# Softmax denominators of the attention epilogue moved from ScalarE Ln/Exp to VectorE block transposes and a 16-wide reciprocal

A Trainium2 kernel in raw Bass for eight cores, reviewed for correctness before it was run.

## The reference

~~~python
import numpy as np
import jax
import jax.numpy as jnp
def _softmax(x, axis=-1):
    return jax.nn.softmax(x, axis=axis)
def _gelu(x):
    return jax.nn.gelu(x, approximate=True)
def _silu(x):
    return jax.nn.silu(x)
def _sigmoid(x):
    return jax.nn.sigmoid(x)
def _layernorm(x, axis=-1, eps=1e-5):
    m = jnp.mean(x, axis=axis, keepdims=True)
    v = jnp.var(x, axis=axis, keepdims=True)
    return (x - m) / jnp.sqrt(v + eps)
def _scatter_add(tgt, idx, src, axis=0):
    return tgt.at[idx].add(src)
def _segment_sum(src, seg, n):
    return jax.ops.segment_sum(src, seg, n)
kernel_name = 'mk_seq_preln_d1_jaxref_1024_676e24'
def setup_inputs(seed: int = 0):
    np.random.seed(seed)
    _w = jnp.asarray
    def _L0_attn_setup():
        import jax, jax.numpy as jnp
        import numpy as np
        key = jax.random.key(seed)
        k1, k2, k3 = jax.random.split(key, 3)
        B, S, D, N = (2, 2048, 1024, 16)
        H = D // N
        x = jax.random.normal(k1, (B, S, D), dtype=jnp.float32)
        W_qkv = jax.random.normal(k2, (N, D, 3 * H), dtype=jnp.float32) / np.sqrt(D).astype(np.float32)
        W_out = jax.random.normal(k3, (N, H, D), dtype=jnp.float32) / np.sqrt(D).astype(np.float32)
        return {'x': x, 'W_qkv': W_qkv, 'W_out': W_out}
    _L0_attn_in = _L0_attn_setup()
    def _L0_ffn_setup():
        import jax, jax.numpy as jnp
        import numpy as np
        B, S, D = (4, 2048, 1024)
        N_EXPERTS, EXPERT_SIZE = (16, 256)
        WIDTH = N_EXPERTS * EXPERT_SIZE
        key = jax.random.key(seed)
        k_x, k_w1, k_w2, k_g = jax.random.split(key, 4)
        x = jax.random.normal(k_x, (B, S, D), dtype=jnp.float32)
        w1 = jax.random.normal(k_w1, (D, WIDTH), dtype=jnp.float32) / np.sqrt(D).astype(np.float32)
        b1 = jnp.zeros((WIDTH,), dtype=jnp.float32)
        w2 = jax.random.normal(k_w2, (WIDTH, D), dtype=jnp.float32) / np.sqrt(WIDTH).astype(np.float32)
        b2 = jnp.zeros((D,), dtype=jnp.float32)
        return {'x': x, 'w1': w1, 'b1': b1, 'w2': w2, 'b2': b2}
    _L0_ffn_in = _L0_ffn_setup()
    _d = {
        "L0_attn_x": _L0_attn_in["x"],
        "L0_attn_W_qkv": _L0_attn_in["W_qkv"],
        "L0_attn_W_out": _L0_attn_in["W_out"],
        "L0_ffn_w1": _L0_ffn_in["w1"],
        "L0_ffn_b1": _L0_ffn_in["b1"],
        "L0_ffn_w2": _L0_ffn_in["w2"],
        "L0_ffn_b2": _L0_ffn_in["b2"],
    }
    _x0 = _d["L0_attn_x"]
    _d["L0_attn_x"] = jax.random.normal(jax.random.fold_in(jax.random.key(seed), 1), (8, 2048, 1024), dtype=_x0.dtype)
    del _x0
    return _d
def reference(L0_attn_x, L0_attn_W_qkv, L0_attn_W_out, L0_ffn_w1, L0_ffn_b1, L0_ffn_w2, L0_ffn_b2):
    def _L0_attn_ref(x, W_qkv, W_out):
        import jax, jax.numpy as jnp
        import numpy as np
        B, S, D = x.shape
        head_dim = W_qkv.shape[-1] // 3
        qkv = jnp.einsum('bsd,ndh->bnsh', x, W_qkv)
        q, k, v = jnp.split(qkv, 3, axis=-1)
        scale = jnp.asarray(1.0 / np.sqrt(head_dim), dtype=x.dtype)
        attn = jnp.einsum('bnqh,bnkh->bnqk', q, k) * scale
        mask = jnp.asarray(-10000000000.0, dtype=x.dtype) * (1.0 - jnp.tril(jnp.ones((S, S), dtype=x.dtype)))
        attn = jax.nn.softmax(attn + mask, axis=-1)
        out = jnp.einsum('bnqk,bnkh->bnqh', attn, v)
        out = out.reshape(B, -1, S)
        return jnp.einsum('bds,nhd->bsd', out, W_out)
    def _L0_ffn_ref(x, w1, b1, w2, b2):
        import jax, jax.numpy as jnp
        import numpy as np
        B, S, D = (4, 2048, 1024)
        N_EXPERTS, EXPERT_SIZE = (16, 256)
        WIDTH = N_EXPERTS * EXPERT_SIZE
        h = jax.nn.relu(jnp.einsum('bsd,dw->bsw', x, w1) + b1)
        return jnp.einsum('bsw,wd->bsd', h, w2) + b2
    x = L0_attn_x
    x = x + _L0_attn_ref(_layernorm(x, axis=-1), L0_attn_W_qkv, L0_attn_W_out)
    x = x + _L0_ffn_ref(_layernorm(x, axis=-1), L0_ffn_w1, L0_ffn_b1, L0_ffn_w2, L0_ffn_b2)
    return x
~~~

## The kernel before

This version passed the check below.

~~~python
import numpy as np
from contextlib import ExitStack
import concourse.bass as bass
import concourse.mybir as mybir
from concourse.bass_utils import run_bass_kernel_spmd
F32 = mybir.dt.float32
BF16 = mybir.dt.bfloat16
AF = mybir.ActivationFunctionType
ALU = mybir.AluOpType
AP = bass.AP
S = 2048
D = 1024
NH = 16
HD = 64
NPAIR = NH // 2
TC = 16
DC = 8
W1N = 4096
NWW = 32
TF = 512
NG = S // TF
EPS = 1e-5
NEG = -1e10
STEPS = [(qb, j) for qb in range(4) for j in range(4 * qb + 4)]
NST = len(STEPS)
NSTEP = NPAIR * NST
FILL = [8 if j == 0 else 0 if j == 4 * qb + 3 else 1 for qb, j in STEPS]
def step_cols(n):
    pair, si = divmod(n, NST)
    qb, j = STEPS[si]
    qlo = max(128 * j, 512 * qb)
    return pair, qb, j, qlo, 512 * (qb + 1) - qlo, qlo - 512 * qb
def is_last(n):
    qb, j = STEPS[n % NST]
    return j == 4 * qb + 3
def build_program():
    nc = bass.Bass("TRN2", target_bir_lowering=False)
    x_d = nc.dram_tensor("x", [S, D], F32, kind="ExternalInput")
    wqk_d = nc.dram_tensor("wqk", [NPAIR, 128, DC * 256], F32, kind="ExternalInput")
    wv_d = nc.dram_tensor("wv", [2, 128, DC * 512], F32, kind="ExternalInput")
    wout_d = nc.dram_tensor("wout", [NH, HD, D], F32, kind="ExternalInput")
    w1_d = nc.dram_tensor("w1", [D, W1N], F32, kind="ExternalInput")
    b1_d = nc.dram_tensor("b1", [128, NWW], F32, kind="ExternalInput")
    w2_d = nc.dram_tensor("w2", [W1N, D], F32, kind="ExternalInput")
    b2_d = nc.dram_tensor("b2", [1, D], F32, kind="ExternalInput")
    identf_d = nc.dram_tensor("identf", [128, 128], F32, kind="ExternalInput")
    maskd_d = nc.dram_tensor("maskd", [128, 128], F32, kind="ExternalInput")
    y_d = nc.dram_tensor("y", [S, D], F32, kind="ExternalOutput")
    w1b_d = nc.dram_tensor("w1b", [8, 128, DC * 512], BF16, kind="Internal")
    w2b_d = nc.dram_tensor("w2b", [128, NWW * D], BF16, kind="Internal")
    with ExitStack() as ctx:
        def sb(name, shape, dt):
            return ctx.enter_context(nc.sbuf_tensor(name, shape, dt))
        def sem(name):
            return ctx.enter_context(nc.semaphore(name))
        x_sb = sb("x_sb", [128, TC, D], F32)
        lnf_sb = sb("lnf_sb", [128, DC, S], BF16)
        wstage = sb("wstage", [128, 8, 1024], BF16)
        identb = sb("identb_sb", [128, 128], BF16)
        maskd = sb("maskd_sb", [128, 128], BF16)
        b1c_sb = sb("b1c_sb", [128, NWW], F32)
        ones_sb = sb("ones_sb", [128, 128], BF16)
        with nc.sbuf_tensor("wqk0_sb", [128, DC * 256], BF16) as wqk0_sb:
            pass
        b2_sb = sb("b2_sb", [128, D], F32)
        WBp_sb = sb("WBp_sb", [128, NPAIR, HD], F32)
        with nc.sbuf_tensor("lntm_sb", [128, 4, D], BF16) as lntm_sb:
            pass
        osc_sb = sb("osc_sb", [128, 2, 1024], F32)
        bst_sb = sb("bst_sb", [128, 2, 12], F32)
        bag_sb = sb("bag_sb", [128, 16, 2], F32)
        rsd_sb = sb("rsd_sb", [128, 16, 2], F32)
        cst_sb = sb("cst_sb", [128, 1], F32)
        actx = ExitStack()
        def asb(name, shape, dt):
            return actx.enter_context(nc.sbuf_tensor(name, shape, dt))
        v_all = asb("v_all", [128, TC, NPAIR, 192], BF16)
        qpair = asb("qpair", [128, 2, S], BF16)
        with nc.sbuf_tensor("k0_sb", [128, S], BF16):
            with nc.sbuf_tensor("wout_sb", [128, DC, D], BF16) as wout_sb:
                pass
        kpair = asb("kpair", [128, 2, S], BF16)
        p_sb = asb("p_sb", [128, 3, 1024], BF16)
        rec_sb = asb("rec_sb", [128, 512], F32)
        t_sb = asb("t_sb", [128, TC, 128], BF16)
        actx.close()
        w2hi_sb = sb("w2hi_sb", [128, 16, D], BF16)
        h1_sb = sb("h1_sb", [128, NWW, TF], BF16)
        lnf2_sb = sb("lnf2_sb", [128, 2, DC, TF], BF16)
        with nc.psum_tensor([128, 8, 1024], BF16) as arenab:
            pass
        arena = ctx.enter_context(nc.psum_tensor([128, 8, 512], F32))
        AR = 8 * 512
        def bankap(b, n=512, row0=0, rows=128):
            return AP(arena, row0 * AR + b * 512, [[AR, rows], [1, n]])
        def w2ap(ww, col):
            if ww < 16:
                return AP(lnf_sb, ww * D + col, [[16 * D, 128], [1, 512]])
            return AP(w2hi_sb, (ww - 16) * D + col, [[16 * D, 128], [1, 512]])
        def slotap(s, dims):
            return AP(wstage, s * 1024, [[8 * 1024, 128]] + dims)
        x_in = [sem(f"x_in{c}") for c in range(TC)]
        cst_in, mask_in, b1_in = sem("cst_in"), sem("mask_in"), sem("b1_in")
        wout_in = [sem(f"wout_in{i}") for i in range(4)]
        wv_in = [sem(f"wv_in{i}") for i in range(2)]
        wqk0_in = sem("wqk0_in")
        wqk_in = [sem(f"wqk_in{i}") for i in range(4)]
        w1_cast, w2_cast = sem("w1_cast"), sem("w2_cast")
        w1b_in = [sem(f"w1b_in{i}") for i in range(2)]
        w2b_in = [sem(f"w2b_in{i}") for i in range(4)]
        b2_in, y_out = sem("b2_in"), sem("y_out")
        pe_wb, pe_tp, pe_v, pe_qk = sem("pe_wb"), sem("pe_tp"), sem("pe_v"), sem("pe_qk")
        pe_s, pe_pv = sem("pe_s"), sem("pe_pv")
        pe_f1, pe_f2 = sem("pe_f1"), sem("pe_f2")
        act_rstd, act_lnf, act_v = sem("act_rstd"), sem("act_lnf"), sem("act_v")
        act_p, act_rec = sem("act_p"), sem("act_rec")
        dve_init, dve_wb, dve_st = sem("dve_init"), sem("dve_wb"), sem("dve_st")
        dve_ln, dve_qk = sem("dve_ln"), sem("dve_qk")
        dve_oc, dve_t = sem("dve_oc"), sem("dve_t")
        dve_h1, dve_y = sem("dve_h1"), sem("dve_y")
        pool_b2, pool_ones = sem("pool_b2"), sem("pool_ones")
        def sync(e):
            for c in range(TC):
                e.dma_start(
                    x_sb[:, c, :], AP(x_d, c * 128 * D, [[D, 128], [1, D]])
                ).then_inc(x_in[c], 16)
            e.dma_start(b1c_sb[:, :], b1_d.ap()).then_inc(b1_in, 16)
            def w1_load(n):
                e.dma_start(
                    slotap(4 * (n % 2), [[1, DC * 512]]),
                    AP(w1b_d, (n % 8) * 128 * DC * 512, [[DC * 512, 128], [1, DC * 512]]),
                ).then_inc(w1b_in[n % 2], 16)
            e.wait_ge(w1_cast, 16 * 8)
            for n in range(2):
                e.wait_ge(pe_qk, 56 + 8 * n)
                w1_load(n)
            e.wait_ge(w2_cast, 16 * 8)
            for i in range(4):
                if i == 2:
                    e.wait_ge(pe_pv, NSTEP)
                buf = lnf_sb if i < 2 else w2hi_sb
                e.dma_start(
                    AP(buf, (i % 2) * 8 * D, [[16 * D, 128], [1, 8 * D]]),
                    AP(w2b_d, i * 8 * D, [[NWW * D, 128], [1, 8 * D]]),
                ).then_inc(w2b_in[i], 16)
            for g in range(NG):
                for n in range(8 * g + 2, min(8 * g + 10, 8 * NG)):
                    e.wait_ge(pe_f1, 4 * (n - 2) + 4)
                    w1_load(n)
                for i in range(8 * g, 8 * g + 8):
                    e.wait_ge(dve_y, i + 1)
                    e.dma_start(
                        AP(y_d, (i // 2) * 128 * D + 512 * (i % 2), [[D, 128], [1, 512]]),
                        x_sb[:, i // 2, 512 * (i % 2):512 * (i % 2) + 512],
                    ).then_inc(y_out, 16)
            e.wait_ge(b1_in, 16)
            for c in range(TC):
                e.wait_ge(x_in[c], 16)
            for i in range(4):
                e.wait_ge(w2b_in[i], 16)
            for i in range(2):
                e.wait_ge(w1b_in[i], 16 * 16)
            e.wait_ge(y_out, 16 * 8 * NG)
        def gpsimd(e):
            e.dma_start(identb[:, :], identf_d.ap()).then_inc(cst_in, 16)
            e.dma_start(maskd[:, :], maskd_d.ap()).then_inc(mask_in, 16)
            e.dma_start(
                wqk0_sb[:, :], AP(wqk_d, 0, [[DC * 256, 128], [1, DC * 256]])
            ).then_inc(wqk0_in, 16)
            for h in range(2):
                if h == 1:
                    e.wait_ge(x_in[11], 16)
                e.dma_start(
                    slotap(4 * h, [[1, DC * 512]]),
                    AP(wv_d, h * 128 * DC * 512, [[DC * 512, 128], [1, DC * 512]]),
                ).then_inc(wv_in[h], 16)
            e.wait_ge(x_in[TC - 1], 16)
            for k in range(4):
                e.dma_start(
                    wout_sb[:, 2 * k:2 * k + 2, :],
                    AP(wout_d, k * 256 * D, [[D, 128], [128 * D, 2], [1, D]]),
                ).then_inc(wout_in[k], 16)
            e.memset(
                AP(v_all, 64, [[TC * NPAIR * 192, 128], [192, TC * NPAIR], [1, 64]]), 1.0
            ).then_inc(pool_ones)
            for n in range(1, NPAIR):
                if n <= 4:
                    e.wait_ge(pe_v, TC if n <= 2 else 2 * TC)
                else:
                    e.wait_ge(pe_qk, 8 * (n - 4) + 8)
                e.dma_start(
                    slotap(2 * ((n - 1) % 4), [[1, DC * 256]]),
                    AP(wqk_d, n * 128 * DC * 256, [[DC * 256, 128], [1, DC * 256]]),
                ).then_inc(wqk_in[(n - 1) % 4], 16)
                if n == 4:
                    e.dma_start(b2_sb[:, :], AP(b2_d, 0, [[0, 128], [1, D]])).then_inc(b2_in, 16)
                if n >= 4:
                    for k in range(2 * n - 8, 2 * n - 6):
                        e.dma_start(
                            AP(w1b_d, k * 128 * DC * 512, [[DC * 512, 128], [512, DC], [1, 512]]),
                            AP(w1_d, 512 * k, [[W1N, 128], [128 * W1N, DC], [1, 512]]),
                        ).then_inc(w1_cast, 16)
                        e.dma_start(
                            AP(w2b_d, 4 * k * D, [[NWW * D, 128], [D, 4], [1, D]]),
                            AP(w2_d, 4 * k * 128 * D, [[D, 128], [128 * D, 4], [1, D]]),
                        ).then_inc(w2_cast, 16)
            e.wait_ge(b2_in, 16)
            for c in range(TC):
                e.wait_ge(dve_ln, TC + c + 1)
                e.tensor_add(x_sb[:, c, :], x_sb[:, c, :], b2_sb[:, :]).then_inc(pool_b2)
            e.wait_ge(cst_in, 16)
            e.wait_ge(mask_in, 16)
            e.wait_ge(w1_cast, 16 * 8)
            e.wait_ge(w2_cast, 16 * 8)
            for i in range(4):
                e.wait_ge(wout_in[i], 16)
            e.wait_ge(wqk0_in, 16)
            for i in range(2):
                e.wait_ge(wv_in[i], 16)
            for i in range(4):
                e.wait_ge(wqk_in[i], 32 if i < 3 else 16)
        def tensor(e):
            def transposes(buf, bank):
                for dc in range(DC):
                    mm = e.transpose(
                        AP(arenab, bank * 1024 + dc * 128, [[2 * AR, 128], [1, 128]]),
                        lntm_sb[:, buf, dc * 128:(dc + 1) * 128], identb[:, :])
                mm.then_inc(pe_tp)
            def ln1_transposes(c):
                e.wait_ge(dve_ln, c + 1)
                if c >= 2:
                    e.wait_ge(act_lnf, c - 1)
                transposes(c % 4, c % 2)
            def v_half(u):
                h, c = divmod(u, TC)
                if c == 0:
                    e.wait_ge(wv_in[h], 16)
                if u >= 4:
                    e.wait_ge(act_v, u - 3)
                for dc in range(DC):
                    mm = e.matmul(
                        bankap(2 + u % 4),
                        lnf_sb[:, dc, c * 128:(c + 1) * 128],
                        AP(wstage, 4 * h * 1024 + dc * 512, [[8 * 1024, 128], [1, 512]]),
                        start=(dc == 0), stop=(dc == DC - 1),
                        skip_group_check=True)
                mm.then_inc(pe_v)
            def qk(pair, m):
                ch, dc = divmod(m, DC)
                g, isk, done = ch // 2, ch % 2, 8 * pair + ch
                if pair == 0 and m == 0:
                    e.wait_ge(wqk0_in, 16)
                elif m == 0:
                    e.wait_ge(wqk_in[(pair - 1) % 4], 16 * ((pair - 1) // 4 + 1))
                if pair == 0 and dc == 0:
                    e.wait_ge(act_lnf, 4 * g + 4)
                if dc == 0 and done >= 2:
                    e.wait_ge(dve_qk, done - 1)
                mm = e.matmul(
                    bankap(6 + isk),
                    wqk0_sb[:, dc * 256 + isk * 128:dc * 256 + isk * 128 + 128]
                    if pair == 0 else
                    AP(wstage, ((pair - 1) % 4) * 2048 + dc * 256 + isk * 128,
                       [[8 * 1024, 128], [1, 128]]),
                    lnf_sb[:, dc, g * 512:(g + 1) * 512],
                    start=(dc == 0), stop=(dc == DC - 1), skip_group_check=True)
                if dc == DC - 1:
                    mm.then_inc(pe_qk)
            def score(n):
                pair, qb, j, qlo, w, off = step_cols(n)
                pr, bank = pair % 2, 2 * (n % 2)
                if j == 0:
                    e.wait_ge(dve_qk, 8 * pair + 2 * qb + 2)
                for h in range(2):
                    mm = e.matmul(
                        AP(arena, (bank + h) * 512 + off, [[AR, 128], [1, w]]),
                        kpair[h * 64:(h + 1) * 64, pr, j * 128:(j + 1) * 128],
                        qpair[h * 64:(h + 1) * 64, pr, qlo:qlo + w],
                        start=True, stop=True, skip_group_check=True)
                if qlo == 128 * j:
                    if n == 0:
                        e.wait_ge(mask_in, 16)
                    for h in range(2):
                        mm = e.matmul(
                            AP(arena, (bank + h) * 512 + off, [[AR, 128], [1, 128]]),
                            maskd[:, :], identb[:, :],
                            start=False, stop=True, skip_group_check=True)
                mm.then_inc(pe_s)
            def pv(n):
                pair, qb, j, _, w, off = step_cols(n)
                for h in range(2):
                    mm = e.matmul(
                        AP(arena, (4 + h) * 512 + off, [[AR, 128], [1, w]]),
                        v_all[:, j, pair, 64 * h:64 * h + 128],
                        AP(p_sb, (n % 3) * 1024 + h * 512, [[3 * 1024, 128], [1, w]]),
                        start=(j == 0), stop=(j == 4 * qb + 3), skip_group_check=True)
                mm.then_inc(pe_pv)
            e.wait_ge(cst_in, 16)
            for c in range(4):
                ln1_transposes(c)
            for g in range(4):
                for m in range(16 * g, 16 * g + 16):
                    qk(0, m)
                for t in range(4):
                    v_half(4 * g + t)
                    if g < 3 and t in (1, 2):
                        ln1_transposes(4 * g + 2 * t + 2)
                        ln1_transposes(4 * g + 2 * t + 3)
            e.wait_ge(dve_init, 1)
            for c in range(TC):
                if c == 12:
                    e.wait_ge(act_lnf, TC)
                    for kc in range(DC):
                        if kc % 2 == 0:
                            e.wait_ge(wout_in[kc // 2], 16)
                        for h in range(2):
                            mm = e.matmul(
                                bankap(h), ones_sb[:, 0:128],
                                wout_sb[:, kc, h * 512:(h + 1) * 512],
                                start=(kc == 0), stop=(kc == DC - 1), skip_group_check=True)
                    mm.then_inc(pe_wb)
                if c == TC - 1:
                    e.wait_ge(dve_wb, 1)
                    score(0)
                v_half(TC + c)
            e.wait_ge(act_v, 2 * TC - 2)
            score(1)
            e.wait_ge(act_v, 2 * TC)
            e.wait_ge(pool_ones, 1)
            for n in range(NSTEP):
                pair, qb, j, _, _, _ = step_cols(n)
                m = sum(FILL[:n % NST])
                fill = range(m, m + FILL[n % NST]) if pair + 1 < NPAIR else ()
                e.wait_ge(act_p, n + 1)
                if n + 2 < NSTEP:
                    score(n + 2)
                if j == 0:
                    for m in fill:
                        qk(pair + 1, m)
                    if n > 0:
                        e.wait_ge(dve_oc, 2 * (4 * pair + qb))
                pv(n)
                if j > 0:
                    for m in fill:
                        qk(pair + 1, m)
            e.wait_ge(dve_oc, 8 * NPAIR)
            for t in range(4):
                e.wait_ge(dve_ln, TC + t + 1)
                transposes(t, 4 + t)
            for g in range(NG):
                e.wait_ge(act_lnf, TC + 4 * g + 4)
                for ww in range(NWW):
                    n = NWW * g + ww
                    if ww % 4 == 0:
                        e.wait_ge(w1b_in[(n // 4) % 2], 16 * (n // 8 + 1))
                    if n >= 4:
                        e.wait_ge(dve_h1, n - 3)
                    for dc in range(DC):
                        mm = e.matmul(
                            bankap(ww % 4, TF),
                            AP(wstage, 4 * ((n // 4) % 2) * 1024 + dc * 512 + (ww % 4) * 128,
                               [[8 * 1024, 128], [1, 128]]),
                            lnf2_sb[:, g % 2, dc, :],
                            start=(dc == 0), stop=(dc == DC - 1), skip_group_check=True)
                    mm.then_inc(pe_f1)
                    if g + 1 < NG and ww in (16, 18, 20, 22):
                        t = (ww - 16) // 2
                        e.wait_ge(dve_ln, TC + 4 * (g + 1) + t + 1)
                        if t >= 2:
                            e.wait_ge(act_lnf, TC + 4 * (g + 1) + t - 1)
                        transposes(t, 4 + t % 2)
                for i in range(8 * g, 8 * g + 8):
                    c2, dh = (i // 2) % 4, i % 2
                    if i >= 2:
                        e.wait_ge(dve_y, i - 1)
                    for ww in range(NWW):
                        if i == 0 and ww % 8 == 0:
                            e.wait_ge(w2b_in[ww // 8], 16)
                        if i == 8 * g and ww >= 28:
                            e.wait_ge(dve_h1, NWW * g + ww + 1)
                        mm = e.matmul(
                            bankap(6 + dh), h1_sb[:, ww, 128 * c2:128 * c2 + 128],
                            w2ap(ww, 512 * dh),
                            start=(ww == 0), stop=(ww == NWW - 1), skip_group_check=True)
                    mm.then_inc(pe_f2)
        def scalar(e):
            def rstd(k, i0, n, st):
                e.wait_ge(dve_st, st)
                e.activation(
                    AP(rsd_sb, i0 * 2, [[32, 128], [2, n]]),
                    AP(bag_sb, i0 * 2 + 1, [[32, 128], [2, n]]),
                    AF.Ln, bias=cst_sb[:, 0:1])
                e.drain()
                e.activation(
                    AP(rsd_sb, i0 * 2 + 1, [[32, 128], [2, n]]),
                    AP(rsd_sb, i0 * 2, [[32, 128], [2, n]]),
                    AF.Exp, scale=-0.5).then_inc(act_rstd)
            def lnf_evict(idx, dst, bank):
                e.wait_ge(pe_tp, idx + 1)
                e.activation(
                    dst, AP(arenab, bank * 1024, [[2 * AR, 128], [128, 8], [1, 128]]),
                    AF.Identity).then_inc(act_lnf)
            def ln1_evict(c):
                lnf_evict(c, lnf_sb[:, :, c * 128:c * 128 + 128], c % 2)
            def v_evict(u):
                h, c = divmod(u, TC)
                e.wait_ge(pe_v, u + 1)
                e.activation(
                    AP(v_all, c * NPAIR * 192 + 4 * h * 192,
                       [[TC * NPAIR * 192, 128], [192, 4], [128, 2], [1, HD]]),
                    AP(arena, (2 + u % 4) * 512, [[AR, 128], [128, 4], [64, 2], [1, HD]]),
                    AF.Identity).then_inc(act_v)
            e.wait_ge(dve_init, 2)
            for i in range(2):
                rstd(i, 2 * i, 2, 2 * i + 2)
                ln1_evict(2 * i)
                ln1_evict(2 * i + 1)
            for g in range(4):
                for i in range(2):
                    if g < 3:
                        c = 4 * g + 4 + 2 * i
                        rstd(c // 2, c, 2, c + 2)
                    v_evict(4 * g + 2 * i)
                    if g < 3 and i == 1:
                        ln1_evict(c - 2)
                        ln1_evict(c - 1)
                    v_evict(4 * g + 2 * i + 1)
                if g < 3:
                    ln1_evict(c)
                    ln1_evict(c + 1)
            for c in range(TC):
                v_evict(TC + c)
            def reciprocal(ep):
                e.wait_ge(dve_oc, 2 * ep + 2)
                if ep >= 1:
                    e.wait_ge(dve_t, ep)
                e.activation(rec_sb[0:64, :], osc_sb[64:128, ep % 2, 0:512], AF.Ln)
                e.activation(rec_sb[64:128, :], osc_sb[0:64, ep % 2, 512:1024], AF.Ln)
                e.drain()
                e.activation(rec_sb[:, :], rec_sb[:, :], AF.Exp, scale=-1.0).then_inc(act_rec)
            ep = 0
            for n in range(NSTEP):
                _, _, _, _, w, off = step_cols(n)
                e.wait_ge(pe_s, n + 1)
                if n >= 3:
                    e.wait_ge(pe_pv, n - 2)
                e.activation(
                    AP(p_sb, (n % 3) * 1024, [[3 * 1024, 128], [512, 2], [1, w]]),
                    AP(arena, 2 * (n % 2) * 512 + off, [[AR, 128], [512, 2], [1, w]]),
                    AF.Exp, scale=0.125).then_inc(act_p)
                if n >= 3 and is_last(n - 3):
                    reciprocal(ep)
                    ep += 1
            reciprocal(ep)
            for g in range(NG):
                rstd(8 + g, 4 * (g % 2), 4, TC + 4 * g + 4)
                for t in range(4):
                    lnf_evict(
                        TC + 4 * g + t, lnf2_sb[:, g % 2, :, t * 128:t * 128 + 128],
                        4 + t if g == 0 else 4 + t % 2)
        def vector(e):
            def stats(src, idx):
                pb = idx % 2
                e.drain()
                e.bn_stats(bst_sb[:, pb, 0:6], x_sb[:, src, 0:512])
                e.bn_stats(bst_sb[:, pb, 6:12], x_sb[:, src, 512:1024])
                e.drain()
                e.bn_aggr(bag_sb[:, idx, :], bst_sb[:, pb, :]).then_inc(dve_st)
            def normalize(k, src, idx, buf, used):
                if used > 0:
                    e.wait_ge(pe_tp, used)
                e.drain()
                e.wait_ge(act_rstd, k + 1)
                e.tensor_scalar(
                    lntm_sb[:, buf, :], x_sb[:, src, :],
                    bag_sb[:, idx, 0:1], rsd_sb[:, idx, 1:2],
                    op0=ALU.subtract, op1=ALU.mult).then_inc(dve_ln)
            def qk_evict(pair, ch):
                dst = kpair if ch % 2 else qpair
                g = ch // 2
                e.wait_ge(pe_qk, 8 * pair + ch + 1)
                e.tensor_copy(
                    dst[:, pair % 2, g * 512:(g + 1) * 512], bankap(6 + ch % 2)
                ).then_inc(dve_qk)
            def o_copy(n):
                pair, qb, _, _, _, _ = step_cols(n)
                ep = 4 * pair + qb
                e.wait_ge(pe_pv, n + 1)
                for h in range(2):
                    e.tensor_copy(
                        osc_sb[:, ep % 2, h * 512:(h + 1) * 512], bankap(4 + h)
                    ).then_inc(dve_oc)
            def o_finish(ep):
                pair, qb = divmod(ep, 4)
                e.wait_ge(act_rec, ep + 1)
                e.tensor_mul(
                    AP(rec_sb, 0, [[512, 128], [32, 16], [1, 32]]),
                    AP(rec_sb, 0, [[512, 128], [32, 16], [1, 32]]),
                    AP(WBp_sb, pair * HD + 16 * qb, [[NPAIR * HD, 128], [1, 16], [0, 32]]))
                e.drain()
                for h in range(2):
                    for par in range(2):
                        e.tensor_mul(
                            AP(t_sb, par * 64 * TC * 128 + h * 64 + 16 * qb,
                               [[TC * 128, 64], [128, TC], [1, 16]]),
                            AP(osc_sb, h * 64 * 2048 + (ep % 2) * 1024 + h * 512 + par,
                               [[2048, 64], [2, TC], [32, 16]]),
                            AP(rec_sb, h * 64 * 512 + par, [[512, 64], [2, TC], [32, 16]]))
                e.drain()
                xs = AP(x_sb, 128 * pair + 16 * qb, [[TC * D, 128], [D, TC], [64, 2], [1, 16]])
                e.tensor_add(
                    xs, xs,
                    AP(t_sb, 16 * qb, [[TC * 128, 128], [128, TC], [64, 2], [1, 16]]),
                ).then_inc(dve_t)
            e.memset(ones_sb[:, :], 1.0).then_inc(dve_init)
            e.memset(cst_sb[:, 0:1], EPS).then_inc(dve_init)
            for i in range(8):
                for c in (2 * i, 2 * i + 1):
                    e.wait_ge(x_in[c], 16)
                    stats(c, c)
                for c in (2 * i, 2 * i + 1):
                    normalize(i, c, c, c % 4, c - 3)
                if i >= 2 and i % 2 == 0:
                    qk_evict(0, i - 2)
                    qk_evict(0, i - 1)
            qk_evict(0, 6)
            qk_evict(0, 7)
            e.wait_ge(pe_wb, 1)
            for h in range(2):
                cp = e.tensor_copy(
                    WBp_sb[64 * h:64 * h + 64, :, :],
                    AP(arena, 64 * h * AR + 64 * h, [[AR, 64], [128, NPAIR], [1, HD]]))
            cp.then_inc(dve_wb)
            ep = 0
            for n in range(NSTEP):
                pair, si = divmod(n, NST)
                if n >= 4 and is_last(n - 4):
                    o_finish(ep)
                    ep += 1
                if pair + 1 < NPAIR:
                    for ch in range(sum(FILL[:si]) // DC, sum(FILL[:si + 1]) // DC):
                        qk_evict(pair + 1, ch)
                if is_last(n):
                    o_copy(n)
            e.drain()
            o_finish(ep)
            for t in range(4):
                stats(t, t)
            for t in range(4):
                normalize(8, t, t, t, TC)
            e.wait_ge(b1_in, 16)
            for g in range(NG):
                i0 = 4 * ((g + 1) % 2)
                for ww in range(NWW):
                    e.wait_ge(pe_f1, NWW * g + ww + 1)
                    e.tensor_scalar(
                        h1_sb[:, ww, :], bankap(ww % 4, TF), b1c_sb[:, ww:ww + 1], 0.0,
                        op0=ALU.add, op1=ALU.max).then_inc(dve_h1)
                    if g + 1 < NG:
                        if ww in (1, 3, 5, 7):
                            t = ww // 2
                            stats(4 * (g + 1) + t, i0 + t)
                        if ww in (11, 12, 13, 14):
                            t = ww - 11
                            normalize(9 + g, 4 * (g + 1) + t, i0 + t, t, TC + 4 * g + 4)
                for i in range(8 * g, 8 * g + 8):
                    c, dh = i // 2, i % 2
                    e.wait_ge(pe_f2, i + 1)
                    if dh == 0:
                        e.wait_ge(pool_b2, c + 1)
                    e.tensor_add(
                        x_sb[:, c, 512 * dh:512 * dh + 512], bankap(6 + dh),
                        x_sb[:, c, 512 * dh:512 * dh + 512]).then_inc(dve_y)
        with nc.Block() as block:
            block.sync(sync)
            block.gpsimd(gpsimd)
            block.tensor(tensor)
            block.vector(vector)
            block.scalar(scalar)
    return nc
def kernel(L0_attn_x, L0_attn_W_qkv, L0_attn_W_out, L0_ffn_w1, L0_ffn_b1,
           L0_ffn_w2, L0_ffn_b2):
    x = np.ascontiguousarray(np.asarray(L0_attn_x, dtype=np.float32))
    wqkv = np.ascontiguousarray(np.asarray(L0_attn_W_qkv, dtype=np.float32))
    wqk = np.ascontiguousarray(
        wqkv[:, :, :128].reshape(NPAIR, 2, DC, 128, 2, HD).transpose(0, 3, 2, 4, 1, 5)
    ).reshape(NPAIR, 128, DC * 256)
    wv = np.ascontiguousarray(
        wqkv[:, :, 128:].reshape(2, NH // 2, DC, 128, HD).transpose(0, 3, 2, 1, 4)
    ).reshape(2, 128, DC * 512)
    wout = np.ascontiguousarray(np.asarray(L0_attn_W_out, dtype=np.float32))
    w1 = np.ascontiguousarray(np.asarray(L0_ffn_w1, dtype=np.float32))
    b1 = np.ascontiguousarray(np.asarray(L0_ffn_b1, dtype=np.float32).reshape(NWW, 128).T)
    w2 = np.ascontiguousarray(np.asarray(L0_ffn_w2, dtype=np.float32))
    b2 = np.ascontiguousarray(np.asarray(L0_ffn_b2, dtype=np.float32)).reshape(1, -1)
    identf = np.eye(128, dtype=np.float32)
    maskd = np.triu(np.full((128, 128), NEG, dtype=np.float32), 1)
    nc = build_program()
    in_maps = []
    for b in range(8):
        in_maps.append({
            "x": np.ascontiguousarray(x[b]),
            "wqk": wqk, "wv": wv, "wout": wout, "w1": w1, "b1": b1,
            "w2": w2, "b2": b2, "identf": identf, "maskd": maskd,
        })
    res = run_bass_kernel_spmd(nc, in_maps, core_ids=list(range(8)))
    out = np.stack([np.asarray(r["y"]) for r in res.results], axis=0)
    return out
~~~

## The change

The change takes the softmax reciprocal off ScalarE, which is busy with the score exponentials, and computes it inside `o_finish` on VectorE. The denominators sit replicated over 64 partitions, so a 32x32 block transpose packs each block's 32 values across partitions. Only 16 columns per partition then need `reciprocal` and the multiplication by the `W_out` column sums. A second block transpose of the broadcast `r16_sb` restores the `rec_sb` layout that the four final multiplies already use, and the `act_rec` handshake goes away.

~~~diff
--- before.py
+++ after.py
@@ -81,8 +81,9 @@
                 pass
         kpair = asb("kpair", [128, 2, S], BF16)
         p_sb = asb("p_sb", [128, 3, 1024], BF16)
         rec_sb = asb("rec_sb", [128, 512], F32)
+        r16_sb = asb("r16_sb", [128, 16], F32)
         t_sb = asb("t_sb", [128, TC, 128], BF16)
         actx.close()
         w2hi_sb = sb("w2hi_sb", [128, 16, D], BF16)
         h1_sb = sb("h1_sb", [128, NWW, TF], BF16)
@@ -112,9 +113,9 @@
         pe_wb, pe_tp, pe_v, pe_qk = sem("pe_wb"), sem("pe_tp"), sem("pe_v"), sem("pe_qk")
         pe_s, pe_pv = sem("pe_s"), sem("pe_pv")
         pe_f1, pe_f2 = sem("pe_f1"), sem("pe_f2")
         act_rstd, act_lnf, act_v = sem("act_rstd"), sem("act_lnf"), sem("act_v")
-        act_p, act_rec = sem("act_p"), sem("act_rec")
+        act_p = sem("act_p")
         dve_init, dve_wb, dve_st = sem("dve_init"), sem("dve_wb"), sem("dve_st")
         dve_ln, dve_qk = sem("dve_ln"), sem("dve_qk")
         dve_oc, dve_t = sem("dve_oc"), sem("dve_t")
         dve_h1, dve_y = sem("dve_h1"), sem("dve_y")
@@ -429,17 +430,8 @@
                     ln1_evict(c)
                     ln1_evict(c + 1)
             for c in range(TC):
                 v_evict(TC + c)
-            def reciprocal(ep):
-                e.wait_ge(dve_oc, 2 * ep + 2)
-                if ep >= 1:
-                    e.wait_ge(dve_t, ep)
-                e.activation(rec_sb[0:64, :], osc_sb[64:128, ep % 2, 0:512], AF.Ln)
-                e.activation(rec_sb[64:128, :], osc_sb[0:64, ep % 2, 512:1024], AF.Ln)
-                e.drain()
-                e.activation(rec_sb[:, :], rec_sb[:, :], AF.Exp, scale=-1.0).then_inc(act_rec)
-            ep = 0
             for n in range(NSTEP):
                 _, _, _, _, w, off = step_cols(n)
                 e.wait_ge(pe_s, n + 1)
                 if n >= 3:
@@ -447,12 +439,8 @@
                 e.activation(
                     AP(p_sb, (n % 3) * 1024, [[3 * 1024, 128], [512, 2], [1, w]]),
                     AP(arena, 2 * (n % 2) * 512 + off, [[AR, 128], [512, 2], [1, w]]),
                     AF.Exp, scale=0.125).then_inc(act_p)
-                if n >= 3 and is_last(n - 3):
-                    reciprocal(ep)
-                    ep += 1
-            reciprocal(ep)
             for g in range(NG):
                 rstd(8 + g, 4 * (g % 2), 4, TC + 4 * g + 4)
                 for t in range(4):
                     lnf_evict(
@@ -491,13 +479,18 @@
                         osc_sb[:, ep % 2, h * 512:(h + 1) * 512], bankap(4 + h)
                     ).then_inc(dve_oc)
             def o_finish(ep):
                 pair, qb = divmod(ep, 4)
-                e.wait_ge(act_rec, ep + 1)
+                e.transpose(rec_sb[0:64, :], osc_sb[64:128, ep % 2, 0:512])
+                e.transpose(rec_sb[64:128, :], osc_sb[0:64, ep % 2, 512:1024])
+                e.drain()
+                e.reciprocal(r16_sb[:, :], AP(rec_sb, 0, [[512, 128], [32, 16]]))
+                e.drain()
                 e.tensor_mul(
-                    AP(rec_sb, 0, [[512, 128], [32, 16], [1, 32]]),
-                    AP(rec_sb, 0, [[512, 128], [32, 16], [1, 32]]),
-                    AP(WBp_sb, pair * HD + 16 * qb, [[NPAIR * HD, 128], [1, 16], [0, 32]]))
+                    r16_sb[:, :], r16_sb[:, :],
+                    AP(WBp_sb, pair * HD + 16 * qb, [[NPAIR * HD, 128], [1, 16]]))
+                e.drain()
+                e.transpose(rec_sb[:, :], AP(r16_sb, 0, [[16, 128], [1, 16], [0, 32]]))
                 e.drain()
                 for h in range(2):
                     for par in range(2):
                         e.tensor_mul(
~~~

## The check

The check is the build for the chip, then a run in the instruction-level simulator with its race detector on. The run must end, and the outputs must be finite and agree with the reference within bounds. The ways it can end:

A. it passes
B. a data race: two accesses to the same memory (SBUF, PSUM or DRAM) that nothing orders, a PSUM bank conflict among them
C. a semaphore race: a wait that different increments can meet, or an increment or clear that is not ordered with a wait and can change what the wait sees
D. deadlock or hang: instructions wait on each other for ever, whether the build finds the cycle, the simulator stops, or the run times out
E. NaN or inf turns up in an output or on the way
F. wrong values: finite, but they differ from the reference by more than the check allows
G. a read of memory that was never written or still holds another tile's data, or an access out of bounds
H. the build refuses the kernel: no space, an operand or instruction that the hardware rules do not allow, or a check of the builder such as low-precision accumulation
I. the chip stops the program with an error

## The review, before the run

**Layout and values.** Head 0's denominators are in `osc_sb[64:128, ., 0:512]` and head 1's in `osc_sb[0:64, ., 512:1024]`, each replicated over 64 partitions.
- The block transpose gives `rec[32p+a, 32i+b] = den[32i+a]`.
- Taking every 32nd column gives `r16[32p+a, i] = 1/den[32i+a]`.
- `WBp_sb` is constant within each partition half, so the 16-wide multiply picks the right `WB[16*qb+i]`.
- The last transpose reads `r16[32p+a, i]` broadcast over 32 columns and yields `WB[i]/den[32i+b]` at column `32i+b`. This equals the old `rec_sb`, so the four following multiplies stay correct.

**Space and aliases.** `r16_sb` adds 64 bytes per partition. The `actx` region grows from 77824 to 77888 bytes, below the 81920 that `w2hi_sb`, `h1_sb` and `lnf2_sb` take over it.
- `wout_sb` overlays `rec_sb`, `r16_sb` and nearly all of `t_sb`. VectorE has already waited on `pe_wb`, so this is safe.
- `lnf2_sb` overlays `rec_sb`, `r16_sb` and `t_sb`. ScalarE writes it only after `dve_st`, which follows the last `o_finish` and the drain in `stats`.
- `lntm_sb` shares `osc_sb`'s bytes. The rewrite in `normalize` comes after drains.

**Semaphores.** `act_rec` has lost both its increment and its wait. `dve_t` still counts but nobody waits on it. `dve_oc` still reaches 64, and PE's waits on it are unchanged. ScalarE loses waits and gains none, so no new cycle appears.

**Hazards inside `o_finish`.** Drains separate transpose from reciprocal, reciprocal from multiply, multiply from transpose, and transpose from the final multiplies. Reuse of `rec_sb`, `r16_sb` and `osc_sb` by the next epoch is behind the drain that precedes the `x_sb` add.

**Least trusted place: entry to `o_finish`.** `o_copy(n)` writes `osc_sb` on VectorE. Previously `o_finish` began with `e.wait_ge(act_rec, ep + 1)`. ScalarE incremented that only after `e.wait_ge(dve_oc, 2 * ep + 2)`, so the copies were complete. The old VectorE reads of `osc_sb` also came after a drain.

The first instructions are now `e.transpose(rec_sb[0:64, :], osc_sb[64:128, ep % 2, 0:512])` and its twin. In the loop no drain and no wait on `dve_oc` stands before them. Only the final call after the loop has `e.drain()`.

Tracing pair 0:
- `o_copy(3)` runs.
- At n=4, FILL's running sum goes from 10 to 18, so `qk_evict(1, 1)` runs.
- At n=7, `o_finish(0)` runs.
- The evict's `pe_qk` increment is issued on PE before PE's own `dve_oc` wait, so it does not prove that the copies landed.

In pair 7 the guard `pair + 1 < NPAIR` is false and no evict exists. `o_copy` at si=3, 11 and 23 is followed directly by `o_finish` at si=7, 15 and 27. The second transpose reads columns 512:1024 with just one instruction between it and the copy that wrote them.

The Trainium skill's VectorE page says the automatic flush between VectorE instructions does not make a same-engine read-after-write safe without a semaphore wait or similar separation. It also reports that one intervening operation removed the staleness on silicon. A detector that works from ordering has no reason to credit that gap. The rest of this kernel drains between dependent VectorE instructions, which fits a detector that tracks engine pipelining.

**Other doubts.**
- The third transpose takes a `[128,16,32]` zero-step input into a `[128,512]` output. A strict shape check could refuse it.
- The transposes are fp32, and the first moves partitions 64:128 to 0:64, its twin 0:64 to 64:128. The starts are aligned to 32, so this is probably legal.
- The reciprocal's numerics are no worse than exp(-ln).

Chances: A 29%, B 54%, C 1%, D 1%, E 1%, F 4%, G 1%, H 8%, I 1%.

Forecast: B

## The result

The version failed with a data race.

~~~text
RaceCondition: Single-core race (core 0)
READ(osc_sb) without proper synchronization with prior op WRITE(osc_sb) which is DVE instruction #78, but this READ is only synchronized with DVE instructions through #76.
Prior Instruction I-5891 : DVE TensorCopy out=[dt.float32@osc_sb_set:[[2048, 128], [1, 512]]] in=[dt.float32@arena_44_set+2048:[[4096, 128], [1, 512]]]  update:S[dve_oc]++1
Current Instruction I-5895 : DVE StreamTranspose out=[dt.float32@rec_sb_set:[[512, 64], [1, 512]]] in=[dt.float32@osc_sb_set+131072:[[2048, 64], [1, 512]]] 
~~~

## The repair

A later version passed the same check. Against the failing version:

~~~diff
--- before.py
+++ after.py
@@ -480,6 +480,7 @@
                     ).then_inc(dve_oc)
             def o_finish(ep):
                 pair, qb = divmod(ep, 4)
+                e.drain()
                 e.transpose(rec_sb[0:64, :], osc_sb[64:128, ep % 2, 0:512])
                 e.transpose(rec_sb[64:128, :], osc_sb[0:64, ep % 2, 512:1024])
                 e.drain()
~~~

## Why

**The fault.** `o_copy(n)` writes `osc_sb` on VectorE. In the failing version `o_finish` opens with `e.transpose(rec_sb[0:64, :], osc_sb[64:128, ep % 2, 0:512])`, which reads that data on the same engine. Inside the step loop, no drain or wait that proves the copies complete stands between them.

The change removed `e.wait_ge(act_rec, ep + 1)`. ScalarE raised `act_rec` only after `e.wait_ge(dve_oc, 2 * ep + 2)`, so the old first line sent the copies' completion back to VectorE through ScalarE. The old reads of `osc_sb` also came after a drain. Inside the loop the new transposes had neither.

**Matching the message.** The prior write reads `arena_44_set+2048`, which is 4*512, bank 4: the h=0 copy. The read starts at 131072 = 64*2048, which is partition 64, column 0 and `ep % 2` equal to 0: the first transpose.

Counting VectorE work without drains and waits gives:
- two memsets;
- 16*(3+1) = 64 instructions of stats and normalize;
- eight pair-0 evictions;
- two `WBp_sb` copies, the second being #76;
- `qk_evict(1, 0)` at n=0, which is #77;
- the h=0 copy of `o_copy(3)`, which is #78.

The numbering rule is inferred from this fit. The fit places the report in epoch 0, with the transpose at n=7.

I-5891 to I-5895 also fits if waits are numbered. The sequence is h=0 copy, h=1 copy, wait and copy of `qk_evict(1, 1)` at n=4, then the transpose.

**Why only #76.** PE passes `e.wait_ge(dve_wb, 1)` before `score(0)`, and #76 raised `dve_wb`. VectorE's later waits on PE carry that back.

The last such wait before the transpose is for `pe_qk` 10, at the end of pair 1's chunk 1 (m=15). PE needs `dve_qk` 9, which is #77, only for m=16. It waits on `dve_oc` only after the fill. Neither proof reaches VectorE before n=7.

The schedule repeats this for every `o_finish` in the loop, 31 of 32. In pair 7 there is no eviction at all. Only the final call has an `e.drain()` in front of it.

**The repair.** The single `e.drain()` at the head of `o_finish` waits for VectorE to finish its earlier work. It therefore orders both copies before both transposes, in every epoch. This supplies the missing ordering and does not merely hide the report. Before the last call it is redundant with the drain already there. The repair has no other line.

Since the repaired version passed, the `r16_sb` placement, the transposes' shapes and the numerics were acceptable to this check. Waiting on `dve_oc` for `2 * ep + 2` in place of the drain would restore the old ordering more directly; not run. The tool stopped at the first transpose, so a separate report on the second was not seen.

## On a chip

The ordering is missing on the chip too, since the Trainium skill's "VectorE: DVE Perf Modes" page says the automatic flush does not make a same-engine read-after-write safe. Harm looks unlikely in this form: that page measured one intervening VectorE instruction removing the staleness, which every such read here has, and its model of held instructions would hold the first transpose because its input starts in a different quadrant from the last SBUF read. No chip run is shown.

## The review in hindsight

The review was right in letter and place. The deciding step was asking what the deleted `e.wait_ge(act_rec, ep + 1)` had carried. It found that ScalarE's wait on `dve_oc` was the proof that the copies were complete, and that "no drain and no wait on `dve_oc`" replaced it inside the loop.

The second useful step was testing the only candidate for accidental ordering. It traced FILL from 10 to 18 at n=4, found `qk_evict(1, 1)`, and saw that its `pe_qk` increment precedes PE's `dve_oc` wait. The tool's "only synchronized with DVE instructions through #76" agrees with that.

It counted the spacing for the second transpose alone, one instruction in pair 7, but the first has the same spacing there, since the h=1 copy stands between it and the h=0 copy it reads. The tool stopped at the first, which runs earlier and has the same fault. That is a difference of emphasis, and one drain covers both. Its doubts about the zero-step transpose input and the fp32 partition move were settled, as far as this check goes, by the repaired version passing.

## What to carry to other kernels

When work moves from one engine to another and a semaphore goes with it, list every ordering that semaphore carried, including the return of an engine's own completion to itself. A write and a later read of the same bytes on the same engine still need a drain or a semaphore wait that proves the write complete, and other instructions between them did not satisfy the race detector here. When an unrelated wait seems to cover the gap, find where the other engine's increment stands relative to its own wait on the producer.
